# A change to a kernel

A Trainium2 kernel in raw Bass. Each change is traced through the code before it is run; then its result is given, and at the end why.

## The inputs

From the reference program:

~~~python
kernel_name = 'mk_gnn_resnorm_d2_gnn_r16_2f83c0'
~~~

The reference program's inputs, by name, type and shape:

~~~text
x: float32 [2500, 128]
src: int32 [82500]
dst: int32 [82500]
edge_attr_100: float32 [82500, 100]
edge_weight: float32 [82500]
L0_gnn_mlp_w1: float32 [6, 100, 128]
L0_gnn_mlp_b1: float32 [6, 128]
L0_gnn_mlp_w2: float32 [6, 128, 128]
L0_gnn_mlp_b2: float32 [6, 128]
L0_gnn_conv_w1: float32 [6, 128, 128]
L0_gnn_conv_w2: float32 [6, 128, 128]
L0_gnn_conv_b2: float32 [6, 128]
L0_gnn_lin_w: float32 [6, 128, 128]
L0_gnn_lin_b: float32 [6, 128]
L1_gnn_W1: float32 [3, 128, 128]
L1_gnn_b1: float32 [3, 128]
L1_gnn_W2: float32 [3, 128, 128]
L1_gnn_b2: float32 [3, 128]
L1_gnn_eps: float32 [3]
~~~

## The kernel

This version passes the check below. Parts that the changes do not touch are left out, as marked.

~~~python
import concourse.bass as bass
from concourse import mybir
from contextlib import ExitStack
import math
P = 128
N = 2500
E = 82500
F = 128
G = 100
L0 = 6
L1 = 3
TPG = 4
GE = TPG * P
M = 4
U = 24
J = U // M
NIT = 7
BLK = 125
BLOCKS = -(-N // BLK)
NP_GROUPS = NIT * J
NQ_GROUPS = NIT * J * (M - 1)
# ... lines 22 to 28 left out
BG = -(-REAL // (L0 * NIT))
BT = BG * TPG
NG = BG * L0 * NIT
# ... lines 32 to 38 left out
WIN, PWIN = 32, 128
KMAX = N // WIN + 1
FILL_CHUNK, FILL_FIRST = 4, 14
CH = 512
NCH = -(-N // CH)
NP = NCH * CH
START_MAX = N
NCOL = N + WIN
AGG = N + PWIN
NB = NP // P
PAD = 2 * TPG
LEAD = M
# ... lines 51 to 56 stand in the diff
RANK_BLOCKS = 3
RANK_CHUNKS = [(b, min(b + RANK_BLOCKS, BLOCKS)) for b in range(0, BLOCKS, RANK_BLOCKS)]
CUTOFF = 10.0
LN2 = math.log(2.0)
XCLAMP = 40.0
# ... lines 62 to 66 left out
NW_CW2, NW_LIN, NW_NEXT, NW_CB2, NW_LB, NW_N = 0, F, 2 * F, 3 * F, 3 * F + 1, 3 * F + 2
# ... lines 68 to 76 left out
def gnn_program(nc, xT_d, srcc_d, dst_d, plan_d, ew_d, attr_d, rec_d, edge_w_d, b2_d, first_w_d, node_w_d, gin_w_d,
# ... lines 78 to 85 left out
    with ExitStack() as ctx:
# ... lines 87 to 90 left out
        def sem(name):
            return ctx.enter_context(nc.semaphore(name))
        def slot_sems(name, n=M):
            return [sem(f"{name}{i}") for i in range(n)]
        hT = sb("hT", [P, NP])
        aggT = sb("aggT", [P, AGG])
# ... lines 97 to 101 left out
        half_col = sb("half_col", [P, 1])
        half_pi = sb("half_pi", [P, 1])
        eps_col = sb("eps_col", [P, 1])
        early_now = sb("early_now", [P, NIT], i32)
# ... lines 106 to 111 left out
        node_w = sb("node_w", [P, NW_N])
        cb2_ln2 = sb("cb2_ln2", [P, 1])
# ... lines 114 to 191 left out
        stage = rows[:, 0:NCH, :]
# ... lines 193 to 201 left out
        xc = sb("xc", [P, 2, GE])
        first_w = xc[:, 1, 0:F]
# ... lines 204 to 206 left out
        hid = sb("hid", [P, 3, GE])
        lg = msg
        picked = hid[:, 2, :]
        read_back = hid[:, :, 0:TPG * REC].rearrange("p b (j r) -> p b j r", r=REC)
# ... lines 211 to 214 left out
        ps_h, ps_w, (ps_a, ps_g) = (psum(name, 2) for name in ("ps_h", "ps_w", "ps_a"))
        ps_turn = [ps_a, ps_g]
        ps_rank = ps_h + ps_w + ps_turn
        ps_pair = ctx.enter_context(nc.psum_tensor("ps_pair", [P, 1024], f32))
        ps_t = [ps_pair[:, 0:512], ps_pair[:, 512:1024]]
        ps_c = ps_pair[:, 0:(NB + 1) * WIN]
        ps_dev = [t[:, :] for t in ps_h] + ps_t
# ... lines 222 to 232 left out
        edge_w_in, node_w_in, gin_w_in = sem("edge_w_in"), sem("node_w_in"), sem("gin_w_in")
# ... lines 234 to 254 left out
            ("hi_done", "mid_done", "lo_done", "agg_sum", "agg_in"))
        proj_done, proj_copied = sem("proj_done"), sem("proj_copied")
        n_prod1, n_clamp, n_exp, n_act, n_ssp, n_prod2 = (sem(s) for s in
# ... lines 258 to 263 stand in the diff
        ln_dev, ln_sq, ln_var, ln_newton, ln_log, ln_inv, ln_done, ln_keep = (sem(s) for s in
            ("ln_dev", "ln_sq", "ln_var", "ln_newton", "ln_log", "ln_inv", "ln_done", "ln_keep"))
        out_done = sem("out_done")
# ... lines 267 to 270 left out
        table_rows = [t.rearrange("(c j p) f -> c p j f", j=CH // P, p=P) for t in table_d]
        def load_starts(engine, starts, first, most):
            return nc.values_load_multi_w_load_instructions(starts[0:1, bass.ds(first, TPG)], engines=(engine,),
# ... lines 274 to 292 left out
        class Uses:
# ... lines 294 to 299 left out
            def reg(self, each, index, scale=1):
                key = (each, index, scale)
                if key not in self.regs:
                    self.regs[key] = self.eng.snap((self.n * each + index) * scale)
# ... lines 304 to 320 left out
        def wait_rows(eng, done, it, u):
            use = use_of(u)
            last = (NIT - 1) * J * (M - 1)
# ... lines 324 to 330 left out
            eng.wait_ge(rows_in[use % RS], eng.snap(done * (NIT * each - absent[0]) + it * each + landed))
        def tiles_at(i):
            return [q for q in range(BT) if COUNT_STEP[q] == i]
        def nodes_in(c):
# ... lines 335 to 340 stand in the diff
            eng.wait_ge(counts_ready, 1)
            return eng.value_load(most_edges_i[0:1, 0:1], min_val=0, max_val=COUNT_MAX + 1)
        block = ctx.enter_context(nc.Block())
        @block.sync
        def _(sp):
# ... lines 346 to 350 left out
            sp.dma_start(hT[:, :], xT_d).then_inc(first_in, 16)
# ... lines 352 to 357 left out
            sp.dma_start(node_w[:, :], node_w_d[0]).then_inc(node_w_in, 16)
# ... lines 359 to 361 left out
            for c in range(CLEARS):
                sp.dma_start(zeros[:, c, :], aggT[:, 0:PT * REC // CLEARS]).then_inc(perm_clear, 16)
# ... lines 364 to 383 left out
            def node_rows(half, rows_stored, rows_used):
                sp.wait_ge(table_in, rows_stored)
                sp.wait_ge(mm2_done[(U - 1) % M], rows_used)
                sp.dma_start(table.rearrange("p (b f) -> p b f", f=F), table_blocks[half]).then_inc(node_rows_in, 16)
            def edge_loads(layer):
                half = sp.snap(layer & 1)
                with sp.Fori(0, K) as k:
                    with sp.Fori(0, NIT) as it:
                        uses = Uses(sp, layer * (K * NIT) + k * NIT + it).ready(-4, 0, 4)
                        for u in range(U):
                            if u == M:
                                with sp.If(k * NIT + it < 1):
                                    rows_stored = sp.snap(layer * (16 * NCH) + 16 * NCH)
# ... lines 397 to 414 left out
            with sp.Fori(0, L0) as layer:
                edge_loads(layer)
                with sp.If(layer < L0 - 1):
                    sp.wait_ge(add_done[(U - 1) % M], (layer + 1) * (K * (NIT * J)) + PRIME)
                    edge_weights(layer + 1)
            sp.wait_ge(add_done[(U - 1) % M], L0 * (K * (NIT * J)) + PRIME)
            sp.dma_start(xT, xT_d).then_inc(x_in, 16)
            sp.wait_ge(node_w_in, 16 * (L0 + 1))
            sp.wait_ge(proj_done, (L0 + 1) * NCH)
# ... lines 424 to 428 left out
        def _(pool):
            pool.memset(half_pi[:, :], math.pi / 2).then_inc(consts_set, 1)
            pool.memset(half_col[:, :], 0.5).then_inc(consts_set, 1)
# ... lines 432 to 442 left out
            pool.sem_inc(gate, 1)
# ... lines 444 to 454 left out
            def gather(layer, half):
                pool.wait_ge(table_in, layer * (16 * NCH) + 16 * NCH)
                pool.sem_inc(gate, 1)
                with pool.Fori(0, K) as k:
                    for it in range(NIT):
                        uses = Uses(pool, layer * (K * NIT) + k * NIT + it)
                        for u in range(U):
# ... lines 462 to 466 left out
                            pool.sem_inc(gate, 1)
# ... lines 468 to 476 left out
            with pool.If(most > COUNT_MAX):
                each = load_each_passes(pool)
                with pool.Fori(0, L1) as g:
                    pool.wait_ge(table_in, g * (16 * NCH) + (L0 + 2) * (16 * NCH))
                    pool.sem_inc(gate, 1)
                    with pool.Fori(0, each) as k:
                        with pool.Fori(0, EACH) as t:
# ... lines 484 to 487 left out
                            pool.sem_inc(gate, 1)
# ... lines 489 to 492 left out
        def _(pe):
            for s in mm1_done + mm2_done + agg_done + [select_done]:
                pe.sem_inc(s, PRIME)
            for s in tile_counted:
                pe.sem_inc(s, 1)
            def project(d, c, m, copied):
                pe.wait_ge(proj_copied, copied)
                for j in range(CH // P):
                    mm = pe.matmul(ps_t[d % 2][:, j * P:(j + 1) * P], hT[:, c * CH + j * P:c * CH + (j + 1) * P],
                                   m, start=True, stop=True)
                mm.then_inc(proj_done, 1)
# ... lines 504 to 509 left out
            for i in range(2 * len(RANK_CHUNKS)):
                first, end = RANK_CHUNKS[i % len(RANK_CHUNKS)]
# ... lines 512 to 517 left out
            for g in range(NP_GROUPS):
# ... lines 519 to 525 left out
                for t in range(TPG):
                    mm = pe.matmul(ps_w[g % 2][:, t * P:(t + 1) * P], xc[:, g % 2, t * P:(t + 1) * P], ident,
                                   start=True, stop=True)
                mm.then_inc(perm_turned, 1)
            pe.wait_ge(perm_kept, NP_GROUPS)
            K = load_passes(pe)
            def select_rows(uses, it, u, layer):
# ... lines 533 to 537 left out
                for t in range(TPG):
                    mm = pe.matmul(ps_g[:, t * F:(t + 1) * F], select[:, u // M % 2, t * P:(t + 1) * P],
                                   table[:, bass.ds(starts[t], F)], start=True, stop=True)
                mm.then_inc(select_done, 1)
            def second_product(uses, it, u, layer):
# ... lines 543 to 546 left out
                for t in range(TPG):
                    mm = pe.matmul(ps_w[u % 2][:, t * F:(t + 1) * F], hid[:, u % 2, t * P:(t + 1) * P],
                                   edge_w[:, EW_W2:EW_W2 + F], start=False, stop=(t == TPG - 1), skip_group_check=True)
                mm.then_inc(mm2_done[u % M], 1)
            def aggregate(uses, u):
# ... lines 552 to 555 left out
                for t in range(TPG):
                    if permuted(u):
                        mm = pe.matmul(ps_a[:, t * PWIN:(t + 1) * PWIN], msg[:, u % 2, t * F:(t + 1) * F], phot[:, t, :],
                                       start=True, stop=True)
                    else:
                        mm = pe.matmul(ps_a[:, 0:WIN], msg[:, u % 2, t * F:(t + 1) * F], hot[:, (u % M - 1) * TPG + t, :],
                                       start=(t == 0), stop=(t == TPG - 1))
                mm.then_inc(agg_done[u % M], 1)
            def count_tile(uses, q):
# ... lines 565 to 568 left out
                for first in range(0, NB * WIN, 512):
                    end = min(first + 512, NB * WIN)
                    pe.matmul(ps_c[:, first:end], low_hot[:, q % 2, :], pair_hot[:, q % 2, first:end],
# ... lines 572 to 574 left out
            def chunk_prod1(start, done):
                pe.wait_ge(proj_copied, done + (NCH + 1))
                pe.matmul(ps_t[0], node_w[:, NW_CW2:NW_CW2 + F], aggT[:, bass.ds(start, CH)],
                          start=True, stop=True).then_inc(n_prod1, 1)
            def chunk_prod2(done):
                pe.wait_ge(n_ssp, done)
                pe.matmul(ps_t[1], node_w[:, NW_LIN:NW_LIN + F], step_one, start=True, stop=True
                          ).then_inc(n_prod2, 1)
            def chunk_project(done):
                pe.wait_ge(h_done, done)
                for j in range(CH // P):
                    mm = pe.matmul(ps_t[0][:, j * P:(j + 1) * P], step_one[:, j * P:(j + 1) * P],
                                   node_w[:, NW_NEXT:NW_NEXT + F], start=True, stop=True)
                mm.then_inc(proj_done, 1)
            def prime(layer):
                pe.wait_ge(edge_w_in, layer * 32 + 32)
                pe.wait_ge(b1_set, layer + 1)
                pe.wait_ge(h_kept, layer * NCH + 1)
                for j in range(2):
                    for t in range(TPG):
                        mm = pe.matmul(ps_w[j][:, t * F:(t + 1) * F], ones_row[:, :], b2_row[:, :], start=(t == 0),
                                       stop=(t == TPG - 1), skip_group_check=True)
                mm.then_inc(primed, 1)
# ... lines 598 to 626 stand in the diff
                with pe.Fori(0, K) as k:
                    with pe.Fori(0, NIT) as it:
                        uses = Uses(pe, layer * (K * NIT) + k * NIT + it).ready(-1, -5)
                        early_step = load_early(pe, it)
                        for i in range(U):
                            uses.wait_attr(i)
                            uses.wait(ssp_done, i - 2)
                            pe.matmul(ps_h[i % 2][:, :], edge_w[0:G1, EW_W1:EW_W1 + F], attr[:, i % AS, :],
                                      start=True, stop=True).then_inc(mm1_done[i % M], 1)
                            if i >= 2:
                                second_product(uses, it, i - 2, layer)
                            else:
                                with pe.If(it > 0):
# ... lines 640 to 645 stand in the diff
                                    chunk_project(layer * NCH + load_early(pe, it, 1))
                            for q in tiles_at(i - 1):
                                count_tile(uses, q)
                            if i >= 4:
                                aggregate(uses, i - 4)
                            else:
                                with pe.If(it > 0):
                                    aggregate(uses, i - 4)
                            if i == 0:
                                with pe.If(early_step > 0):
                                    early = load_early(pe, it, 1)
                                    pe.wait_ge(node_w_in, layer * 16 + 16)
                                    uses.wait(add_done, -1 - ADD_LAG)
                                    uses.wait_count(count_added, -1)
# ... lines 660 to 675 stand in the diff
                    pe.wait_ge(ln_done, r * NCH + c + 1 - len(ps_dev))
                pe.matmul(ps_dev[c % len(ps_dev)], centring, col(hT, c), start=True, stop=False)
                pe.matmul(ps_dev[c % len(ps_dev)], centring, col(xT, c), start=False, stop=True).then_inc(ln_dev, 1)
            def variance(r, c):
                pe.wait_ge(ln_sq, r * NCH + c + 1)
                if r:
                    pe.wait_ge(h_done, (r * L1 + L0) * NCH)
                if c >= 2:
                    pe.wait_ge(ln_done, r * NCH + c - 1)
                pe.matmul(ps_w[c % 2][:, :], mean_mat[:, :], lg[:, c % 2, :], start=True, stop=True).then_inc(ln_var, 1)
            def sum_counts(c):
                if c >= 2:
                    pe.wait_ge(total_seen, c - 1)
                pe.matmul(ps_turn[c % 2][:, 0:nodes_in(c)], ones_mat[:, :], counts[:, NB, c * CH:c * CH + nodes_in(c)],
# ... lines 690 to 702 left out
            pe.wait_ge(x_in, 16)
            pe.wait_ge(centring_set, 1)
            pe.wait_ge(proj_copied, (L0 + 1) * NCH + 2)
            layer_norm(0)
# ... lines 707 to 717 stand in the diff
                          start=True, stop=True).then_inc(n_prod2, 1)
            def turn(g, c):
                if c >= 2 or not isinstance(g, int):
                    pe.wait_ge(staged, g * NCH + c - 1)
                for j in range(CH // P):
                    mm = pe.matmul(ps_turn[c % 2][:, j * P:(j + 1) * P], hT[:, c * CH + j * P:c * CH + (j + 1) * P],
                                   ident[:, :], start=True, stop=True)
                mm.then_inc(turned, 1)
            def sums(g, c, r, blocks):
                for b in blocks:
                    first, last = (r, b) == (0, 0), (r, b) == (2, NB - 1)
                    if c == 0 and b % (CH // P) == 0:
                        pe.wait_ge((hi_done, mid_done, lo_done)[r], g * NCH + b // (CH // P) + 1)
                    if first:
                        pe.wait_ge(agg_in, g * NCH + c + 1)
                    mm = pe.matmul(ps_t[c % 2][:, 0:nodes_in(c)], parts[r][:, b * P:(b + 1) * P],
                                   counts[:, b, c * CH:c * CH + nodes_in(c)], start=first, stop=last)
                    if last:
                        mm.then_inc(agg_sum, 1)
            most = load_most_edges(pe)
            with pe.If(most > COUNT_MAX):
                each = load_each_passes(pe)
                with pe.Fori(0, L1) as g:
                    for c in range(NCH):
                        pe.wait_ge(ln_done, NCH)
                        pe.wait_ge(h_done, g * NCH + L0 * NCH)
                        project(c, c, ident[:, :], g * NCH + (L0 + 1) * NCH + c + 1)
                    with pe.Fori(0, each) as k:
                        with pe.Fori(0, EACH) as t:
                            n = pe.snap(g * (each * EACH) + k * EACH + t)
# ... lines 748 to 757 left out
            with pe.Else():
# ... lines 759 to 762 left out
                with pe.Fori(0, L1) as g:
                    early, late = range(0, NB - CH // P), range(NB - CH // P, NB)
                    sums(g, 0, 0, early)
                    pe.wait_ge(h_done, (g + L0) * NCH)
                    turn(g, NCH - 1)
                    sums(g, 0, 1, early)
# ... lines 769 to 771 left out
                    for c in range(1, NCH + 1):
# ... lines 773 to 780 left out
                        if c < NCH:
                            sums(g, c, 2, range(NB // 2))
                            pe.wait_ge(h_done, (g + L0) * NCH + c)
# ... lines 784 to 787 left out
            for c in range(NCH):
# ... lines 789 to 791 left out
                for j in range(CH // P):
                    mm = pe.matmul(ps_turn[c % 2][:, j * P:(j + 1) * P], hT[:, c * CH + j * P:c * CH + (j + 1) * P],
                                   ident[:, :], start=True, stop=True)
                mm.then_inc(out_prod, 1)
        @block.scalar
        def _(act):
            act.preload_act_table_set("natural_log_exp_and_others")
            act.sem_inc(proj_copied, 2)
            for s in log_done + seeded + [picked_done]:
                act.sem_inc(s, PRIME)
            def store(rows_of_chunk, c, copies, half):
                def to(table):
                    act.wait_ge(proj_copied, copies + 2)
                    act.dma_start(table_rows[table][bass.ds(c, 1)].rearrange("c p j f -> (c p) j f"),
                                  rows_of_chunk.rearrange("p (j f) -> p j f", f=F)).then_inc(table_in, 16)
                if isinstance(half, int):
                    to(half)
                else:
                    with act.If(half > 0):
                        to(1)
                    with act.Else():
                        to(0)
            def project(table, d, c, half):
                act.wait_ge(proj_done, table * NCH + d + 1)
                act.copy(stage[:, c, :], ps_t[d % 2]).then_inc(proj_copied, 1)
                store(stage[:, c, :], c, table * NCH + d + 1, half)
# ... lines 818 to 821 left out
            act.activation(cut[:, :], cut[:, :], ACT.Sin, bias=half_pi[:, :], scale=-math.pi / CUTOFF
                           ).then_inc(cosine_done, 1)
            act.preload_act_table_set("natural_log_exp_and_others")
            for g in range(NP_GROUPS):
# ... lines 826 to 828 left out
                act.copy(ex[0:REC, g % 2, :], ps_h[g % 2][0:REC, :])
                act.copy(msg[:, g % 2, :], ps_w[g % 2][:, :]).then_inc(perm_kept, 1)
            K = load_passes(act)
            def chunk_softplus(done):
                act.wait_ge(n_clamp, done)
                act.activation(step_one, step_one, ACT.Exp).then_inc(n_exp, 1)
                act.wait_ge(n_exp, done)
                act.activation(step_one, step_one, ACT.Ln, bias=half_col[:, :], scale=0.5).then_inc(n_act, 1)
            def chunk_store(c, done, half):
                act.wait_ge(proj_done, done + NCH)
                act.wait_ge(table_in, (done + (NCH - 1)) * 16)
                act.copy(stage_one, ps_t[0]).then_inc(proj_copied, 1)
                store(stage_one, c, done + NCH, half)
            def keep_picked(uses, v):
                uses.wait_permuted(select_done, v)
                uses.wait(msg_done, v - M)
                act.copy(picked, ps_g[:, :]).then_inc(picked_done, 1)
            def seed(uses, v):
# ... lines 847 to 862 stand in the diff
                act.wait_ge(primed, layer + 1)
                act.copy(seed_rows[:, :], ps_w[0][:, 0:F]).then_inc(seed_kept, 1)
                act.wait_ge(seed_kept, layer + 1)
                with act.Fori(0, K) as k:
                    with act.Fori(0, NIT) as it:
                        uses = Uses(act, layer * (K * NIT) + k * NIT + it)
                        uses.ready(-1, -5)
                        early_step = load_early(act, it)
# ... lines 871 to 877 stand in the diff
                                    chunk_store(act.snap(early - 1), layer * NCH + early, next_half)
                            uses.wait(mm1_done, u)
                            act.activation(xc[:, u % 2, :], ps_h[u % 2][:, :], ACT.Exp).then_inc(exp_done, 1)
                            uses.wait_step(exp_done, u)
                            act.activation(xc[:, u % 2, :], xc[:, u % 2, :], ACT.Ln, bias=half_col[:, :]
# ... lines 883 to 886 left out
                                seed(uses, u - 1)
                            else:
                                with act.If(it > 0):
# ... lines 890 to 899 stand in the diff
                              ).then_inc(node_w_in, 16)
            act.wait_ge(table_in, (L0 + 1) * NCH * 16)
            def layer_norm(r):
                for c in range(NCH + 3):
                    if c < NCH:
# ... lines 905 to 907 left out
                        act.activation(lg[:, c % 2, :], ps_dev[c % len(ps_dev)], ACT.Square).then_inc(ln_sq, 1)
                    if 1 <= c <= NCH:
# ... lines 910 to 913 left out
                        act.activation(ex[:, d % 2, :], ps_w[d % 2][:, :], ACT.Ln, bias=eps_col[:, :]
                                       ).then_inc(ln_log, 1)
                        act.wait_ge(ln_log, r * NCH + d + 1)
                        act.activation(ex[:, d % 2, :], ex[:, d % 2, :], ACT.Exp, scale=-0.5).then_inc(ln_inv, 1)
                    if c >= 3 and r == 0:
                        act.wait_ge(ln_done, c - 2)
# ... lines 920 to 928 stand in the diff
                act.wait_ge(turned, g * NCH + c + 1)
                if not isinstance(g, int):
                    act.wait_ge(lo_done, g * NCH + c + 1 - NCH)
                act.copy(stage[:, c, :], ps_turn[c % 2][:, :]).then_inc(staged, 1)
            act.sem_inc(agg_in, 2)
            act.sem_inc(agg_sum, 1)
            most = load_most_edges(act)
            with act.If(most > COUNT_MAX):
                with act.Fori(0, L1) as g:
                    for c in range(NCH):
                        project(g + (L0 + 1), c, c, 0)
                    act.sem_inc(agg_in, NCH)
# ... lines 941 to 943 left out
            with act.Else():
                for c in range(NCH - 1):
                    keep_turned(0, c)
                with act.Fori(0, L1) as g:
                    for c in range(NCH + 1):
                        if c == NCH - 1:
                            act.wait_ge(turned, g * NCH + NCH)
                            act.copy(stage[:, c, :], ps_turn[c % 2][:, :]).then_inc(staged, 1)
                        if c < NCH:
                            act.wait_ge(agg_sum, g * NCH + 1)
                            act.wait_ge(staged, g * NCH + c + 1)
                            act.copy(col(hi, c), stage[:, c, :]).then_inc(hi_done, 1)
                        if c >= 1:
                            act.wait_ge(rest_done, g * NCH + c)
                            act.copy(col(mid, c - 1), stage[:, c - 1, :]).then_inc(mid_done, 1)
                    for c in range(NCH + 1):
# ... lines 960 to 963 left out
                        if c < NCH:
# ... lines 965 to 967 left out
                            act.copy(aggT[:, c * CH:c * CH + nodes_in(c)], ps_t[c % 2][:, 0:nodes_in(c)]
# ... lines 969 to 971 left out
            for c in range(NCH):
                act.wait_ge(out_prod, c + 1)
                act.copy(stage[:, c, :], ps_turn[c % 2][:, :]).then_inc(out_copied, 1)
                act.wait_ge(out_copied, c + 1)
                full = min((N - c * CH) // P, CH // P)
                act.dma_start(out_d[c * CH:c * CH + full * P, :].rearrange("(j p) f -> p j f", p=P),
                              stage[:, c, 0:full * F].rearrange("p (j f) -> p j f", f=F)).then_inc(out_done, 16)
                rest = min(N - c * CH, CH) - full * P
                if rest:
                    act.dma_start(out_d[c * CH + full * P:N, :], stage[0:rest, c, full * F:(full + 1) * F]
# ... lines 982 to 984 left out
        def _(dve):
            for s in ssp_done + msg_done + add_done + part_added + [hot_equal, hot_done]:
                dve.sem_inc(s, PRIME)
            for s in tile_hot + [count_added]:
                dve.sem_inc(s, 1)
            dve.sem_inc(each_add, 1)
            dve.sem_inc(gin_w_free, 1)
            dve.sem_inc(h_kept, 1)
            dve.memset(aggT[:, :], 0.0).then_inc(agg_clear, 1)
# ... lines 994 to 1056 left out
            for c, (first, end) in enumerate(RANK_CHUNKS):
                i = c + len(RANK_CHUNKS)
                dve.wait_ge(rank_sum, i + 1)
                dve.tensor_tensor(running[:, first * RT:end * RT], running[:, first * RT:end * RT],
                                  ps_rank[i % len(ps_rank)][:, 0:(end - first) * RT], ALU.subtract).then_inc(rank_used, 1)
# ... lines 1062 to 1117 left out
            dve.sem_inc(bases_set, 1)
# ... lines 1119 to 1156 left out
            dve.sem_inc(ready, 1)
# ... lines 1158 to 1162 left out
            def match(u):
                if permuted(u):
                    first = u % U // M * TPG
# ... lines 1166 to 1192 left out
            def message(uses, turn, it, u):
# ... lines 1194 to 1201 left out
                dve.tensor_tensor(msg[:, u % 2, :], ps_w[u % 2][:, :], gathered, ALU.mult).then_inc(msg_done[u % M], 1)
# ... lines 1203 to 1251 left out
            def iteration_slices(it, n):
                first, pfirst = it * ((U - J) * TPG), it * (J * TPG)
                dve.tensor_copy(rel_now[:, :], rel[:, bass.ds(first, (U - J) * TPG)]).then_inc(slices_set, 1)
                dve.tensor_copy(cut_now[:, :], cut[:, bass.ds(first, (U - J) * TPG)]).then_inc(slices_set, 1)
# ... lines 1256 to 1258 left out
            def chunk_clamp(done):
                dve.wait_ge(n_prod1, done)
                dve.tensor_scalar(step_one, ps_t[0], node_w[:, NW_CB2:NW_CB2 + 1], XCLAMP, ALU.add, ALU.min
                                  ).then_inc(n_clamp, 1)
            def chunk_ssp(done):
# ... lines 1264 to 1271 stand in the diff
                                             in1=hT[:, bass.ds(start, CH)], op0=ALU.add, op1=ALU.add
                                             ).then_inc(signal, 1)
# ... lines 1274 to 1297 stand in the diff
                                  ).then_inc(cb2_set, 1)
                clear_shift(layer)
                with dve.Fori(0, K) as k:
# ... lines 1301 to 1304 left out
                    with dve.Fori(0, NIT) as it:
                        n = dve.snap(layer * (K * NIT) + k * NIT + it)
# ... lines 1307 to 1309 left out
                        counted = dve.snap(layer * NIT + it)
                        early_step = load_early(dve, it)
                        for i in range(U):
                            if i >= 5:
                                add_window(uses, i - 5, it)
                            else:
                                with dve.If(it > 0):
# ... lines 1317 to 1322 left out
                            uses.wait(mm2_done, i - 2)
                            dve.scalar_tensor_tensor(out=hid[:, i % 2, :], in0=xc[:, i % 2, :], scalar=LOG_MAX,
                                                     in1=ps_h[i % 2][:, :], op0=ALU.min, op1=ALU.max
# ... lines 1326 to 1339 stand in the diff
                                count_slices_now(counted, n)
                            for q in tiles_at(i):
                                count_hot(uses, q, n)
                            for q in tiles_at(i - 2):
                                if q % TPG == TPG - 1:
                                    add_counts(uses, q // TPG, counted)
                    uses = Uses(dve, layer * (K * NIT) + k * NIT + (NIT - 1))
                    for i in range(U, U + 5):
# ... lines 1348 to 1357 stand in the diff
            def layer_norm(r):
                for d in range(NCH):
                    dve.wait_ge(ln_inv, r * NCH + d + 1)
                    y, v, step = ex[:, d % 2, :], ps_w[d % 2][:, :], xc[:, d % 2, :]
# ... lines 1362 to 1370 left out
                    dve.tensor_tensor(col(hT, d), ps_dev[d % len(ps_dev)], step, ALU.mult).then_inc(ln_done, 1)
            dve.tensor_tensor(centring, ident, mean_mat[:, :], ALU.subtract).then_inc(centring_set, 1)
            for c in range(NCH):
                dve.wait_ge(total_summed, c + 1)
                dve.tensor_reduce(most_edges[:, c:c + 1], ps_turn[c % 2][:, 0:nodes_in(c)], AX.X, ALU.max
# ... lines 1376 to 1383 left out
                dve.wait_ge(gin_w_in, g * 16 + 16)
                dve.tensor_scalar(eps1[:, :], gin_w[:, GW_EPS:GW_EPS + 1], 1.0, None, ALU.add).then_inc(eps1_set, 1)
            def gin_z(g, c):
# ... lines 1387 to 1397 stand in the diff
            with dve.If(most > COUNT_MAX):
                each = load_each_passes(dve)
                with dve.Fori(0, L1) as g:
                    set_eps1(g)
                    dve.memset(aggT[:, :], 0.0).then_inc(agg_clear, 1)
                    clear_shift(g + L0)
                    with dve.Fori(0, each) as k:
                        dve.wait_ge(eps1_set, g + 1)
                        dve.wait_ge(agg_clear, g + (L0 + 1))
                        dve.wait_ge(shift_set, g + (L0 + 1))
                        window_starts(L0 * K + g * each + k)
                        with dve.Fori(0, EACH) as t:
                            n = dve.snap(g * (each * EACH) + k * EACH + t)
                            start = dve.value_load(base_i[0:1, bass.ds((t >> 2) + LEAD, 1)], min_val=0, max_val=START_MAX)
                            window_ready(L0 * K + g * each + k)
# ... lines 1413 to 1417 left out
                            window = aggT[:, bass.ds(start, WIN)]
# ... lines 1419 to 1425 left out
                    dve.wait_ge(h_done, (g + L0 + 1) * NCH)
                    dve.sem_inc(gin_w_free, 1)
            with dve.Else():
                with dve.Fori(0, L1) as g:
                    for c in range(NCH + 1):
                        if c < NCH:
                            dve.wait_ge(hi_done, g * NCH + c + 1)
                            dve.tensor_tensor(stage[:, c, :], stage[:, c, :], col(hi, c), ALU.subtract
                                              ).then_inc(rest_done, 1)
                        if c >= 1:
                            dve.wait_ge(mid_done, g * NCH + c)
                            dve.tensor_tensor(col(lo, c - 1), stage[:, c - 1, :],
# ... lines 1438 to 1442 left out
                    dve.wait_ge(h_done, (g + L0 + 1) * NCH)
                    dve.sem_inc(gin_w_free, 1)
            layer_norm(1)
def kernel(x, src, dst, edge_attr_100, edge_weight, L0_gnn_mlp_w1, L0_gnn_mlp_b1, L0_gnn_mlp_w2, L0_gnn_mlp_b2,
# ... lines 1447 to 1467 left out
    for c, it in enumerate(EARLY_AT):
# ... lines 1469 to 1480 left out
    node_w = np.concatenate([arr(L0_gnn_conv_w2), arr(L0_gnn_lin_w), next_w, arr(L0_gnn_conv_b2)[:, :, None],
                             arr(L0_gnn_lin_b)[:, :, None]], axis=2)
    node_w = np.concatenate([node_w, node_w[:1]])
# ... lines 1484 to 1498 left out
~~~

## The check

Each version is built for the chip and then run in the instruction-level simulator with its race detector on. The run must end, and the outputs must be finite and agree with the reference within bounds. A version can fail by a data race, a semaphore race, a deadlock, NaN or inf, wrong values, a read of memory that it has not written, or a refusal by the build. The simulator fills memory that was never written with NaN and refuses most reads of bytes that still belong to an earlier tile. The race detector takes semaphore waits and drains, with what follows from them, as order. Queue order serves between TensorE's matmuls and transposes, except in the row-tile case below; on another engine it does not order a compute instruction's write after an earlier compute instruction's read, whatever the distance. It also counts as data races, when nothing orders them, two engines on one PSUM bank and 32-partition quadrant, reads included; two matmuls from different row tiles of one tiling mode into one bank and quadrant; and two Pool instructions in which different Q7 cores both read or both write the same 16 partitions, the cores being counted from each operand's start partition. A wait on an engine's compute instruction covers its earlier compute instructions. Most reads of SBUF or PSUM bytes last written under another tensor's name are refused, padding included.

## Change 1, to the kernel above

~~~diff
--- before.py
+++ after.py
@@ -51,6 +51,9 @@
 PRIME = 2
 EARLY_AT = [3, 5, 6]
 EARLY = len(EARLY_AT)
+HALF = CH // 2
+NLATE = 2 * (NCH - EARLY)
+STEPS = EARLY + NLATE
 ADD_LAG = 6
 COUNT_MAX = 255
 LOW = P
@@ -258,6 +261,7 @@
             ("n_prod1", "n_clamp", "n_exp", "n_act", "n_ssp", "n_prod2"))
         turned, staged, rest_done = sem("turned"), sem("staged"), sem("rest_done")
         out_prod, out_copied = sem("out_prod"), sem("out_copied")
+        half_h, half_proj, half_copied = sem("half_h"), sem("half_proj"), sem("half_copied")
         x_in, h_kept = sem("x_in"), sem("h_kept")
         h_done, agg_clear, z_done = sem("h_done"), sem("agg_clear"), sem("z_done")
         centring_set = sem("centring_set")
@@ -335,6 +339,12 @@
             return min(CH, N - c * CH)
         def col(t, c):
             return t[:, c * CH:(c + 1) * CH]
+        def half_of(t, i):
+            return t[:, i % 2, i // 2 * HALF:(i // 2 + 1) * HALF]
+        half_first, half_second, half_rows = ([t[:, 0:HALF] for t in banks] for banks in
+                                              (ps_h + ps_turn, ps_w + ps_h, ps_t + ps_turn))
+        def late_col(t, i):
+            return t[:, EARLY * CH + i * HALF:EARLY * CH + (i + 1) * HALF]
         def load_early(eng, it, least=0):
             return eng.value_load(early_now[0:1, bass.ds(it, 1)], min_val=least, max_val=EARLY)
         def load_most_edges(eng):
@@ -598,29 +608,54 @@
             def keep_turning(n):
                 for i in range(n):
                     pe.matmul(ps_g[:, 0:GE], ones_mat[:, :], still[:, :].broadcast_to([P, GE]), start=True, stop=True)
-            def late_chunks(layer, first):
+            def edges_ended(layer):
+                pe.wait_ge(node_w_in, layer * 16 + 16)
                 pe.wait_ge(picked_done, (layer + 1) * (K * (NIT * J)) + PRIME)
-                pe.wait_ge(node_w_in, layer * 16 + 16)
                 pe.wait_ge(add_done[(U - 1) % M], (layer + 1) * (K * (NIT * J)) + PRIME)
-                for c in range(first, NCH + 2):
-                    if c < NCH:
-                        if c >= first + 2:
-                            pe.wait_ge(n_ssp, layer * NCH + c - 1)
+            def chunks_behind_edges(layer):
+                edges_ended(layer)
+                for c in range(EARLY + 2):
+                    if c < EARLY:
+                        if c >= 2:
+                            pe.wait_ge(n_ssp, layer * STEPS + c - 1)
                         pe.matmul(ps_h[c % 2][:, :], node_w[:, NW_CW2:NW_CW2 + F], col(aggT, c),
                                   start=True, stop=True).then_inc(n_prod1, 1)
-                        if c == NCH - 1:
-                            keep_turning(FILL_CHUNK)
                     d = c - 1
-                    if first <= d < NCH:
-                        pe.wait_ge(n_ssp, layer * NCH + d + 1)
-                        if d >= first + 2:
+                    if 0 <= d < EARLY:
+                        pe.wait_ge(n_ssp, layer * STEPS + d + 1)
+                        if d >= 2:
                             pe.wait_ge(h_done, layer * NCH + d - 1)
                         pe.matmul(ps_w[d % 2][:, :], node_w[:, NW_LIN:NW_LIN + F], hid[:, d % 2, :],
                                   start=True, stop=True).then_inc(n_prod2, 1)
                     d = c - 2
-                    if d >= first:
+                    if d >= 0:
                         pe.wait_ge(h_done, layer * NCH + d + 1)
                         project(d, d, node_w[:, NW_NEXT:NW_NEXT + F], layer * NCH + NCH + d + 1)
+            def project_half(layer, i):
+                c, half = EARLY + i // 2, i % 2
+                pe.wait_ge(half_h, layer * NLATE + i + 1)
+                if i < 2:
+                    pe.wait_ge(proj_copied, layer * NCH + NCH + EARLY + 2)
+                for j in range(HALF // P):
+                    first = c * CH + half * HALF + j * P
+                    mm = pe.matmul(half_rows[i][:, j * P:(j + 1) * P], hT[:, first:first + P],
+                                   node_w[:, NW_NEXT:NW_NEXT + F], start=True, stop=True)
+                mm.then_inc(proj_done if half else half_proj, 1)
+            def late_halves(layer):
+                edges_ended(layer)
+                pe.wait_ge(n_ssp, layer * STEPS + EARLY)
+                pe.wait_ge(h_done, layer * NCH + EARLY)
+                for i in range(NLATE + 2):
+                    if i < NLATE:
+                        pe.matmul(half_first[i], node_w[:, NW_CW2:NW_CW2 + F], late_col(aggT, i),
+                                  start=True, stop=True).then_inc(n_prod1, 1)
+                    d = i - 1
+                    if 0 <= d < NLATE:
+                        pe.wait_ge(n_ssp, layer * STEPS + EARLY + d + 1)
+                        pe.matmul(half_second[d], node_w[:, NW_LIN:NW_LIN + F], half_of(hid, d),
+                                  start=True, stop=True).then_inc(n_prod2, 1)
+                    if i >= 2:
+                        project_half(layer, i - 2)
             pe.wait_ge(early_set, 1)
             with pe.Fori(0, L0) as layer:
                 prime(layer)
@@ -640,6 +675,7 @@
                                     second_product(uses, it, i - 2, layer)
                                 if i == 1:
                                     with pe.If(k * NIT + it < 1):
+                                        pe.wait_ge(proj_copied, layer * NCH + NCH + 2)
                                         keep_turning(FILL_FIRST)
                             if i == 3:
                                 with pe.If(early_step > 0):
@@ -660,16 +696,15 @@
                                     chunk_prod1(pe.snap(early * CH - CH), layer * NCH + early)
                             if i == 2:
                                 with pe.If(early_step > 0):
-                                    chunk_prod2(layer * NCH + load_early(pe, it, 1))
+                                    chunk_prod2(layer * STEPS + load_early(pe, it, 1))
                     uses = Uses(pe, layer * (K * NIT) + k * NIT + (NIT - 1))
                     for i in range(U, U + 4):
                         if i - 2 < U:
                             second_product(uses, NIT - 1, i - 2, layer)
                         aggregate(uses, i - 4)
-                with pe.If(load_early(pe, NIT - 1) > 0):
-                    late_chunks(layer, EARLY)
-                with pe.Else():
-                    late_chunks(layer, 0)
+                with pe.If(load_early(pe, NIT - 1) < 1):
+                    chunks_behind_edges(layer)
+                late_halves(layer)
             def centre(r, c):
                 pe.wait_ge(h_done, (r * L1 + L0) * NCH - (NCH - 1 - c) * r)
                 if c >= len(ps_dev):
@@ -707,11 +742,11 @@
             def gin_prod1(g, c):
                 pe.wait_ge(z_done, g * NCH + c + 1)
                 if c >= 2:
-                    pe.wait_ge(n_act, (g + L0) * NCH + c - 1)
+                    pe.wait_ge(n_act, g * NCH + L0 * STEPS + c - 1)
                 pe.matmul(ps_h[c % 2][:, :], gin_w[:, GW_W1:GW_W1 + F], xc[:, c % 2, :],
                           start=True, stop=True).then_inc(n_prod1, 1)
             def gin_prod2(g, c):
-                pe.wait_ge(n_act, (g + L0) * NCH + c + 1)
+                pe.wait_ge(n_act, g * NCH + L0 * STEPS + c + 1)
                 if c >= 2:
                     pe.wait_ge(h_done, (g + L0) * NCH + c - 1)
                 pe.matmul(ps_w[c % 2][:, :], gin_w[:, GW_W2:GW_W2 + F], hid[:, c % 2, :],
@@ -847,16 +882,36 @@
                 uses.wait(msg_done, v - 2)
                 act.copy(ps_w[v % 2][:, :].rearrange("p (t f) -> p t f", f=F),
                          seed_rows[:, :].unsqueeze(1).broadcast_to([P, TPG, F])).then_inc(seeded[v % M], 1)
-            def late_chunks(layer, first, next_half):
-                for c in range(first, NCH + 2):
-                    if c < NCH:
-                        act.wait_ge(n_clamp, layer * NCH + c + 1)
+            def chunks_behind_edges(layer, next_half):
+                for c in range(EARLY + 2):
+                    if c < EARLY:
+                        act.wait_ge(n_clamp, layer * STEPS + c + 1)
                         act.activation(xc[:, c % 2, :], xc[:, c % 2, :], ACT.Exp).then_inc(n_exp, 1)
-                        act.wait_ge(n_exp, layer * NCH + c + 1)
+                        act.wait_ge(n_exp, layer * STEPS + c + 1)
                         act.activation(lg[:, c % 2, :], xc[:, c % 2, :], ACT.Ln, bias=half_col[:, :], scale=0.5
                                        ).then_inc(n_act, 1)
-                    if c >= first + 2:
+                    if c >= 2:
                         project(layer + 1, c - 2, c - 2, next_half)
+            def keep_half(layer, i, next_half):
+                c = EARLY + i // 2
+                if i % 2 == 0:
+                    act.wait_ge(half_proj, layer * (NLATE // 2) + i // 2 + 1)
+                    act.copy(stage[:, c, 0:HALF], half_rows[i]).then_inc(half_copied, 1)
+                else:
+                    act.wait_ge(half_copied, layer * (NLATE // 2) + i // 2 + 1)
+                    act.wait_ge(proj_done, layer * NCH + NCH + c + 1)
+                    act.copy(stage[:, c, HALF:CH], half_rows[i]).then_inc(proj_copied, 1)
+                    store(stage[:, c, :], c, layer * NCH + NCH + c + 1, next_half)
+            def late_halves(layer, next_half):
+                for i in range(NLATE + 2):
+                    if i < NLATE:
+                        act.wait_ge(n_clamp, layer * STEPS + EARLY + i + 1)
+                        act.activation(half_of(xc, i), half_of(xc, i), ACT.Exp).then_inc(n_exp, 1)
+                        act.wait_ge(n_exp, layer * STEPS + EARLY + i + 1)
+                        act.activation(half_of(lg, i), half_of(xc, i), ACT.Ln, bias=half_col[:, :], scale=0.5
+                                       ).then_inc(n_act, 1)
+                    if i >= 2:
+                        keep_half(layer, i - 2, next_half)
             act.wait_ge(early_set, 1)
             with act.Fori(0, L0) as layer:
                 next_half = act.snap((layer + 1) & 1)
@@ -871,7 +926,7 @@
                         for u in range(U):
                             if u == 1:
                                 with act.If(early_step > 0):
-                                    chunk_softplus(layer * NCH + load_early(act, it, 1))
+                                    chunk_softplus(layer * STEPS + load_early(act, it, 1))
                             if u == 3:
                                 with act.If(early_step > 0):
                                     early = load_early(act, it, 1)
@@ -890,10 +945,9 @@
                                     seed(uses, u - 1)
                     uses = Uses(act, layer * (K * NIT) + k * NIT + (NIT - 1))
                     seed(uses, U - 1)
-                with act.If(load_early(act, NIT - 1) > 0):
-                    late_chunks(layer, EARLY, next_half)
-                with act.Else():
-                    late_chunks(layer, 0, next_half)
+                with act.If(load_early(act, NIT - 1) < 1):
+                    chunks_behind_edges(layer, next_half)
+                late_halves(layer, next_half)
                 act.wait_ge(proj_done, layer * NCH + 2 * NCH)
                 act.wait_ge(h_kept, layer * NCH + NCH + 1)
                 act.dma_start(node_w[:, :], node_w_d[bass.ds(layer + 1, 1)].rearrange("a p t -> (a p) t")
@@ -920,9 +974,9 @@
                         act.copy(col(xT, c - 3), col(hT, c - 3)).then_inc(ln_keep, 1)
             layer_norm(0)
             def gin_relu(g, c):
-                act.wait_ge(n_prod1, (g + L0) * NCH + c + 1)
+                act.wait_ge(n_prod1, g * NCH + L0 * STEPS + c + 1)
                 if c >= 2:
-                    act.wait_ge(n_prod2, (g + L0) * NCH + c - 1)
+                    act.wait_ge(n_prod2, g * NCH + L0 * STEPS + c - 1)
                 act.activation(hid[:, c % 2, :], ps_h[c % 2][:, :], ACT.Relu,
                                bias=gin_w[:, GW_B1:GW_B1 + 1]).then_inc(n_act, 1)
             def keep_turned(g, c):
@@ -1264,8 +1318,8 @@
                 dve.wait_ge(n_act, done)
                 dve.scalar_tensor_tensor(out=step_one, in0=ps_t[0], scalar=cb2_ln2[:, :],
                                          in1=step_one, op0=ALU.add, op1=ALU.max).then_inc(n_ssp, 1)
-            def chunk_h(start, done):
-                dve.wait_ge(n_prod2, done)
+            def chunk_h(start, done, second):
+                dve.wait_ge(n_prod2, second)
                 dve.wait_ge(h_kept, done)
                 for out, signal in ((step_one, h_done), (hT[:, bass.ds(start, CH)], h_kept)):
                     dve.scalar_tensor_tensor(out=out, in0=ps_t[1], scalar=node_w[:, NW_LB:NW_LB + 1],
@@ -1274,24 +1328,44 @@
             def after_edges(layer):
                 with dve.If(layer < L0 - 1):
                     prepare_edge_weights(layer + 1)
-            def late_chunks(layer, first):
-                for c in range(first, NCH + 2):
-                    if c < NCH:
-                        dve.wait_ge(n_prod1, layer * NCH + c + 1)
+            def chunks_behind_edges(layer):
+                for c in range(EARLY + 2):
+                    if c < EARLY:
+                        dve.wait_ge(n_prod1, layer * STEPS + c + 1)
                         dve.tensor_scalar(xc[:, c % 2, :], ps_h[c % 2][:, :], node_w[:, NW_CB2:NW_CB2 + 1],
                                           XCLAMP, ALU.add, ALU.min).then_inc(n_clamp, 1)
-                    if first + 1 <= c <= NCH:
+                    if 1 <= c <= EARLY:
                         d = c - 1
-                        dve.wait_ge(n_act, layer * NCH + d + 1)
+                        dve.wait_ge(n_act, layer * STEPS + d + 1)
                         dve.scalar_tensor_tensor(out=hid[:, d % 2, :], in0=ps_h[d % 2][:, :], scalar=cb2_ln2[:, :],
                                                  in1=lg[:, d % 2, :], op0=ALU.add, op1=ALU.max).then_inc(n_ssp, 1)
-                    if c >= first + 2:
+                    if c >= 2:
                         d = c - 2
                         h = col(hT, d)
-                        dve.wait_ge(n_prod2, layer * NCH + d + 1)
+                        dve.wait_ge(n_prod2, layer * STEPS + d + 1)
                         dve.scalar_tensor_tensor(out=h, in0=ps_w[d % 2][:, :], scalar=node_w[:, NW_LB:NW_LB + 1], in1=h,
                                                  op0=ALU.add, op1=ALU.add).then_inc(h_done, 1)
-                dve.sem_inc(h_kept, NCH - first)
+                dve.sem_inc(h_kept, EARLY)
+            def late_halves(layer):
+                for i in range(NLATE + 2):
+                    if i < NLATE:
+                        dve.wait_ge(n_prod1, layer * STEPS + EARLY + i + 1)
+                        dve.tensor_scalar(half_of(xc, i), half_first[i], node_w[:, NW_CB2:NW_CB2 + 1],
+                                          XCLAMP, ALU.add, ALU.min).then_inc(n_clamp, 1)
+                    if 1 <= i <= NLATE:
+                        d = i - 1
+                        dve.wait_ge(n_act, layer * STEPS + EARLY + d + 1)
+                        dve.scalar_tensor_tensor(out=half_of(hid, d), in0=half_first[d], scalar=cb2_ln2[:, :],
+                                                 in1=half_of(lg, d), op0=ALU.add, op1=ALU.max).then_inc(n_ssp, 1)
+                    if i >= 2:
+                        d = i - 2
+                        h = late_col(hT, d)
+                        dve.wait_ge(n_prod2, layer * STEPS + EARLY + d + 1)
+                        dve.scalar_tensor_tensor(out=h, in0=half_second[d], scalar=node_w[:, NW_LB:NW_LB + 1], in1=h,
+                                                 op0=ALU.add, op1=ALU.add).then_inc(half_h, 1)
+                dve.wait_ge(half_h, layer * NLATE + NLATE)
+                dve.sem_inc(h_done, NCH - EARLY)
+                dve.sem_inc(h_kept, NCH - EARLY)
             with dve.Fori(0, L0) as layer:
                 dve.wait_ge(node_w_in, layer * 16 + 16)
                 dve.tensor_scalar(cb2_ln2[:, :], node_w[:, NW_CB2:NW_CB2 + 1], -LN2, None, ALU.add
@@ -1326,14 +1400,14 @@
                                                      ).then_inc(ssp_done[i % M], 1)
                             if i == 0:
                                 with dve.If(early_step > 0):
-                                    chunk_clamp(layer * NCH + load_early(dve, it, 1))
+                                    chunk_clamp(layer * STEPS + load_early(dve, it, 1))
                             if i == 1:
                                 with dve.If(early_step > 0):
-                                    chunk_ssp(layer * NCH + load_early(dve, it, 1))
+                                    chunk_ssp(layer * STEPS + load_early(dve, it, 1))
                             if i == 2:
                                 with dve.If(early_step > 0):
                                     early = load_early(dve, it, 1)
-                                    chunk_h(dve.snap(early * CH - CH), layer * NCH + early)
+                                    chunk_h(dve.snap(early * CH - CH), layer * NCH + early, layer * STEPS + early)
                                 window_ready(layer * K + k)
                                 uses.wait(msg_done, -1)
                                 iteration_slices(it, n)
@@ -1348,10 +1422,9 @@
                         add_window(uses, i - 5, NIT - 1)
                         if i - 3 < U:
                             message(uses, layer * K + k, NIT - 1, i - 3)
-                with dve.If(load_early(dve, NIT - 1) > 0):
-                    late_chunks(layer, EARLY)
-                with dve.Else():
-                    late_chunks(layer, 0)
+                with dve.If(load_early(dve, NIT - 1) < 1):
+                    chunks_behind_edges(layer)
+                late_halves(layer)
                 after_edges(layer)
                 with dve.If(layer < L0 - 1):
                     dve.memset(aggT[:, :], 0.0).then_inc(agg_clear, 1)
@@ -1387,11 +1460,11 @@
                 dve.wait_ge(eps1_set, g + 1)
                 dve.wait_ge(agg_in, g * NCH + c + 3)
                 if c >= 2:
-                    dve.wait_ge(n_prod1, (g + L0) * NCH + c - 1)
+                    dve.wait_ge(n_prod1, g * NCH + L0 * STEPS + c - 1)
                 dve.scalar_tensor_tensor(out=xc[:, c % 2, :], in0=col(hT, c), scalar=eps1[:, :],
                                          in1=col(aggT, c), op0=ALU.mult, op1=ALU.add).then_inc(z_done, 1)
             def gin_h(g, c):
-                dve.wait_ge(n_prod2, (g + L0) * NCH + c + 1)
+                dve.wait_ge(n_prod2, g * NCH + L0 * STEPS + c + 1)
                 dve.tensor_scalar(col(hT, c), ps_w[c % 2][:, :], gin_w[:, GW_B2:GW_B2 + 1], None, ALU.add
                                   ).then_inc(h_done, 1)
             most = load_most_edges(dve)
~~~

### Trace

1. The diff in order.
 - Constants: HALF = 256, NLATE = 4, STEPS = 7, with NCH = 5 and EARLY = 3.
 - Semaphores half_h, half_proj, half_copied.
 - half_of cuts xc/lg/hid slots into 256 columns. half_first = h0,h1,a,g; half_second = w0,w1,h0,h1; half_rows = t0,t1,a,g. late_col covers columns 1536 + 256i.
 - PE: late_chunks splits into chunks_behind_edges (chunks 0..2) and late_halves (chunks 3, 4 as four halves). FILL_CHUNK turning goes, a proj_copied wait precedes FILL_FIRST, and chunk_prod2 counts by STEPS.
 - ACT: the same split, plus keep_half; softplus counts by STEPS.
 - DVE: the same split, h_done raised by sem_inc, and chunk_h gets a separate n_prod2 count.
 - GIN waits on n_prod1, n_prod2, n_act use base L0 * STEPS.

2. Shapes. late_col ends at 1536 + 4*256 = 2560, inside aggT (2628) and hT (2560). half_of for i = 0,1,2,3 gives slot 0 low, slot 1 low, slot 0 high, slot 1 high, all inside 512. Each matmul of `late_halves` writes at most 256 fp32 = 1 KiB in one bank. No operand is a GpSimd or DMA access to PSUM.

3. Do counts agree? Each layer gives 3 + 4 = 7 increments of n_prod1, n_clamp, n_exp, n_act, n_ssp, n_prod2, whether the first three come early or behind the edges. For early = 1, layer 1: chunk_clamp waits n_prod1 >= 8, prod2 n_ssp >= 8, chunk_h n_prod2 >= 8 with h_kept >= 6 (1 primed + 5). chunk_prod1 keeps `layer * NCH + early`, used only on proj_copied, which is right. GIN base is 42 on all printed users. proj_done: odd halves give chunks 3 and 4, total 5 per layer; half_proj and half_copied rise 2 per layer, matching `layer * (NLATE // 2)`.

4. Can late_halves deadlock?
 - Trip 0: PE first[0]; DVE clamp 0; ACT 0.
 - Trip 1: PE first[1], then n_ssp +1; DVE clamp 1 and ssp 0; PE second[0].
 - Trip 2: PE first[2], second[1] after ssp 1, then half_h 1. DVE issues clamp 2, ssp 1, h 0, and h 0 needs only second[0]. ACT does its activations before keep_half(0), so n_act 3 is not held back.
 - Trip 3: PE first[3], second[2] after ssp 2, rows[1] after h 1.
 - Trips 4 and 5: second[3], rows[2], rows[3], each behind a DVE step whose own inputs are complete. The chain ends.

5. Banks inside the pipeline. second[2] goes to h0, last read by ssp 0; PE has waited for `EARLY + d + 1` with d = 2, so ssp 2 and every earlier DVE read are done. second[3] goes to h1 likewise. rows[2] goes to a, last read by ssp 2, behind half_h 3; rows[3] to g, behind half_h 4. rows[0] and rows[1] use t0 and t1: `pe.wait_ge(proj_copied, layer * NCH + NCH + EARLY + 2)` is 10 in layer 0 (2 + 5 + 3), so every ACT read of them is over, and half_h 1 covers chunk_h's reads of ps_t[1].

6. Entry into late_halves. a and g last belonged to aggregate and select_rows; `edges_ended` waits add_done and picked_done. After behind-edges, h0 and w0 were chunk 2's; the waits n_ssp 3 and h_done 3 per layer cover their readers. xc: DVE already waited n_act 3. lg: ACT's first half waits a clamp issued after ssp of chunk 2. hid: DVE waited n_prod2 for chunk 2 in its last behind trip. These pairs are ordered.

7. Is `dve.sem_inc(h_done, NCH - EARLY)` too early? `dve.wait_ge(half_h, layer * NLATE + NLATE)` stands before it and is met only by the fourth h. PE's h_done 3 wait is met by chunks' own increments first. h_kept's bare `sem_inc(h_kept, EARLY)` reaches 5l + 4 only, and waits for the full layer ask 5l + 6, which the later increment gives after that same half_h wait.

8. Stage and the store. Half 0 of a chunk writes stage columns 0:256, half 1 the rest; ACT waits half_copied before the second, then proj_copied (2 + 5 + 4 = 11 for chunk 3, layer 0) before the DMA. Both copies have landed. Each project_half reads hT at `c * CH + half * HALF`, equal to late_col(i), after half_h i + 1.

9. Crossing into the next layer. ACT now reads a and g at the layer's end, which is new. prime writes w0, w1 and mm1 writes h0, h1; their DVE readers are covered by half_h 4. The first write to g is keep_turning, and the first printed aggregate comes at i = 4. The added wait is 12 in layer 1, met by the last copy of layer 0, and a wait on an engine's compute instruction covers its earlier compute instructions, so rows[2]'s copy is included. In layer 0 it is 7 = 2 + 5, already reachable.

10. Same-engine reuse. ACT's next-layer Exp overwrites xc that its own Ln read; the path is n_act, DVE ssp, n_ssp, PE, mm1_done. node_w is reloaded after proj_done and h_kept for the whole layer. The aggT memset follows DVE waits on all n_prod1.

11. After layer 5. ACT may still be copying a and g when PE leaves the loop. layer_norm(0) stands behind `pe.wait_ge(proj_copied, (L0 + 1) * NCH + 2)` = 37 exactly, the last copy. sum_counts also writes ps_turn = a, g. DVE reduces those totals before its first ln_done, which centre(0, 4) needs, so the sums run before centre(0, 4); whether they stand before or after the wait of 37 lies in left-out lines. If before, sum_counts(0) would write bank a against ACT's copy. No printed line settles it.

12. Weighing. Counts, trip order and every printed bank hand-over close. The riskiest new access is ACT's read of a and g at layer end; inside the loop the added proj_copied wait before FILL_FIRST closes it, and before layer_norm the wait for 37 does. The open place is sum_counts after the last layer, which would be a bank race. The printed lines point to a pass, with that race as the main alternative.

Verdict before the run: it passes the check (chance of passing: 64 in 100).

### Result

The version passed the check. It also gave the right result on a Trainium2 chip.

## Why change 1 passed

A near version failed with a data race:

~~~text
PsumBankConflict: PSUM bank conflict (core 0): PE WRITE(ps_pair) and the earlier Activation READ(ps_pair) both use PSUM bank 7, partitions 0-31, and nothing orders them: the earlier instruction is Activation instruction #661 and engine PE is only synchronized with Activation instructions through #660.
Prior Instruction I-8048 : ACT TensorCopy wait:S[half_proj]>=R[Activation_tmp_8045] out=[dt.float32@rows_set+1536:[[3072, 128], [1, 256]]] in=[dt.float32@ps_pair_set+512:[[1024, 128], [1, 256]]]  update:S[half_copied]++1
[cut]
~~~

From that version to this one (the hunks that bear on the fault; 3 others are left out):

~~~diff
--- before.py
+++ after.py
@@ -342,6 +342,6 @@
         def half_of(t, i):
             return t[:, i % 2, i // 2 * HALF:(i // 2 + 1) * HALF]
-        def bank_half(banks, i):
-            return banks[i % 2][:, i // 2 * HALF:(i // 2 + 1) * HALF]
+        half_first, half_second, half_rows = ([t[:, 0:HALF] for t in banks] for banks in
+                                              (ps_h + ps_turn, ps_w + ps_h, ps_t + ps_turn))
         def late_col(t, i):
             return t[:, EARLY * CH + i * HALF:EARLY * CH + (i + 1) * HALF]
@@ -635,8 +635,9 @@
                 c, half = EARLY + i // 2, i % 2
                 pe.wait_ge(half_h, layer * NLATE + i + 1)
-                if half == 0:
-                    pe.wait_ge(proj_copied, layer * NCH + NCH + c + 1)
-                for j in range(half * 2, half * 2 + 2):
-                    mm = pe.matmul(ps_t[c % 2][:, j * P:(j + 1) * P], hT[:, c * CH + j * P:c * CH + (j + 1) * P],
+                if i < 2:
+                    pe.wait_ge(proj_copied, layer * NCH + NCH + EARLY + 2)
+                for j in range(HALF // P):
+                    first = c * CH + half * HALF + j * P
+                    mm = pe.matmul(half_rows[i][:, j * P:(j + 1) * P], hT[:, first:first + P],
                                    node_w[:, NW_NEXT:NW_NEXT + F], start=True, stop=True)
                 mm.then_inc(proj_done if half else half_proj, 1)
@@ -675,4 +676,5 @@
                                 if i == 1:
                                     with pe.If(k * NIT + it < 1):
+                                        pe.wait_ge(proj_copied, layer * NCH + NCH + 2)
                                         keep_turning(FILL_FIRST)
                             if i == 3:
@@ -895,9 +897,9 @@
                 if i % 2 == 0:
                     act.wait_ge(half_proj, layer * (NLATE // 2) + i // 2 + 1)
-                    act.copy(stage[:, c, 0:HALF], ps_t[c % 2][:, 0:HALF]).then_inc(half_copied, 1)
+                    act.copy(stage[:, c, 0:HALF], half_rows[i]).then_inc(half_copied, 1)
                 else:
                     act.wait_ge(half_copied, layer * (NLATE // 2) + i // 2 + 1)
                     act.wait_ge(proj_done, layer * NCH + NCH + c + 1)
-                    act.copy(stage[:, c, HALF:CH], ps_t[c % 2][:, HALF:CH]).then_inc(proj_copied, 1)
+                    act.copy(stage[:, c, HALF:CH], half_rows[i]).then_inc(proj_copied, 1)
                     store(stage[:, c, :], c, layer * NCH + NCH + c + 1, next_half)
             def late_halves(layer, next_half):
~~~

The easiest place to break was the projection, where ACT copies one half out of PSUM while PE writes the next.

In the near version both halves of a chunk used `ps_t[c % 2]`, and for `half` = 1 PE waited only on `half_h`, a DVE count that does not cover ACT's copy. The message names that copy: it waits on `half_proj`, writes `rows_set+1536` (`stage`, chunk 3, 3 * 512) and reads `ps_pair_set+512`, which is `ps_t[1]`. Disjoint columns do not help: the rule, from the message and also the Trainium skill's PSUM page, is one engine at a time per bank and 32-partition quadrant. The PE write is likely the matmuls of half 1 of chunk 3.

Now `half_rows` takes its banks from `ps_t + ps_turn`, so the four halves have four banks and on PE no half waits for another's copy. ACT's earlier reads of the first two banks are covered by `pe.wait_ge(proj_copied, layer * NCH + NCH + EARLY + 2)`, and DVE's earlier reads of them by the wait on `half_h`. DVE's last reads of the `ps_turn` banks come before `half_h` 3 and 4.

ACT's late reads of `ps_turn` are then covered by `pe.wait_ge(proj_copied, layer * NCH + NCH + 2)` before `keep_turning(FILL_FIRST)`. This version without that wait was not run.

The trace in hindsight. The forecast was right. Step 5 decided it, by giving each half its bank and finding the wait for each earlier reader; step 9 added the crossing into the next layer. Recounted: 10 and 11 in layer 0, 12 in layer 1 and 37 after layer 5 all hold. 

Two steps leaned on left-out lines. Step 9 says "The first write to g is keep_turning", but the place where `select_rows` is called is not printed. Step 11 orders the DVE reductions before the first `ln_done`, though DVE's `layer_norm(0)` call is not printed. Its open doubt, `sum_counts` writing `ps_turn` against ACT's last copy, is settled for the simulator by the pass, though the place where `sum_counts` is called is not shown.

To carry over. When a tile is cut into halves so that one engine can copy a half while PE writes the next, check that the halves lie in different PSUM banks or that PE waits for the copy. For each newly borrowed bank, find the wait that covers its last reader on both sides of the layer loop.
